# Ordering of the running-count reads in the edge ranking and slab building stage of a four-layer GNN kernel

A Trainium2 kernel in raw Bass, reviewed for correctness before it was run.

## The reference

~~~python
import numpy as np
import jax
import jax.numpy as jnp
def _softmax(x, axis=-1):
    return jax.nn.softmax(x, axis=axis)
def _gelu(x):
    return jax.nn.gelu(x, approximate=True)
def _silu(x):
    return jax.nn.silu(x)
def _sigmoid(x):
    return jax.nn.sigmoid(x)
def _layernorm(x, axis=-1, eps=1e-05):
    m = jnp.mean(x, axis=axis, keepdims=True)
    v = jnp.var(x, axis=axis, keepdims=True)
    return (x - m) / jnp.sqrt(v + eps)
def _scatter_add(tgt, idx, src, axis=0):
    return tgt.at[idx].add(src)
def _segment_sum(src, seg, n):
    return jax.ops.segment_sum(src, seg, n)
kernel_name = 'mk_gnn_preln_d4_gnn_r8_098d6d'
def setup_inputs(seed: int=0):
    np.random.seed(seed)
    _w = jnp.asarray
    def _rec_inputs():
        import jax
        import jax.numpy as jnp
        _gk = jax.random.key(seed)
        x = -0.000202 + 1 * jax.random.normal(jax.random.fold_in(_gk, 1), (6250, 64), jnp.float32)
        src = jax.random.randint(jax.random.fold_in(_gk, 2), (200000,), 0, 6250, jnp.int32)
        dst = jnp.minimum((6250 * jax.random.uniform(jax.random.fold_in(_gk, 3), (200000,)) ** 2.0).astype(jnp.int32), 49999)
        _o = jnp.argsort(dst, stable=True)
        src = src[_o]
        dst = dst[_o]
        edge_attr_32 = -5.16925e-05 + 1.00005 * jax.random.normal(jax.random.fold_in(_gk, 13), (200000, 32), jnp.float32)
        edge_attr_64 = -9.77346e-05 + 0.999888 * jax.random.normal(jax.random.fold_in(_gk, 14), (200000, 64), jnp.float32)
        edge_weight = jax.random.uniform(jax.random.fold_in(_gk, 16), (200000,), jnp.float32, 0.0, 0.999998)
        return (x, src, dst, edge_attr_32, edge_attr_64, edge_weight)
    x, src, dst, edge_attr_32, edge_attr_64, edge_weight = _rec_inputs()
    def _L0_gnn_setup():
        import jax, jax.numpy as jnp
        import numpy as np
        N_NODES = 12500
        N_EDGES = 400000
        EDGE_OUT = 32
        HID = 128
        NODE_OUT = 64
        N_GRAPHS = 16
        key = jax.random.key(seed)
        ks = jax.random.split(key, 9)
        x = jax.random.normal(ks[0], (N_NODES, 64), dtype=jnp.float32)
        edge_index = jax.random.randint(ks[1], (2, N_EDGES), 0, N_NODES, dtype=jnp.int64)
        edge_attr = jax.random.normal(ks[2], (N_EDGES, EDGE_OUT), dtype=jnp.float32)
        u = jax.random.normal(ks[3], (N_GRAPHS, 1), dtype=jnp.float32)
        batch = jnp.sort(jax.random.randint(ks[4], (N_NODES,), 0, N_GRAPHS, dtype=jnp.int64))
        d_in = 3 * EDGE_OUT + 1
        W1 = jax.random.normal(ks[5], (d_in, HID), dtype=jnp.float32) / np.sqrt(d_in)
        b1 = jnp.zeros((HID,), dtype=jnp.float32)
        W2 = jax.random.normal(ks[6], (HID, NODE_OUT), dtype=jnp.float32) / np.sqrt(HID)
        b2 = jnp.zeros((NODE_OUT,), dtype=jnp.float32)
        return {'x': x, 'edge_index': edge_index, 'edge_attr': edge_attr, 'u': u, 'batch': batch, 'W1': W1, 'b1': b1, 'W2': W2, 'b2': b2}
    _L0_gnn_all = _L0_gnn_setup()
    _L0_gnn_in = {k: v for k, v in _L0_gnn_all.items() if k in ('u', 'W1', 'b1', 'W2', 'b2')}
    del _L0_gnn_all
    def _L1_gnn_setup():
        import jax, jax.numpy as jnp
        import numpy as np
        N_NODES = 12500
        N_EDGES = 200000
        D_FEAT = 64
        EMB_DIM = 64
        def _norm_by_degree(x, degree):
            return x * jax.lax.rsqrt(jnp.maximum(degree.astype(x.dtype), 1.0))[:, None]
        key = jax.random.key(seed)
        k1, k2, k3, k4 = jax.random.split(key, 4)
        x = jax.random.normal(k1, (N_NODES, D_FEAT), dtype=jnp.float32)
        senders = jax.random.randint(k2, (N_EDGES,), 0, N_NODES, dtype=jnp.int32)
        receivers = jax.random.randint(k3, (N_EDGES,), 0, N_NODES, dtype=jnp.int32)
        W = jax.random.normal(k4, (2 * D_FEAT, EMB_DIM), dtype=jnp.float32) * (1.0 / np.sqrt(2 * D_FEAT))
        b = jnp.zeros((EMB_DIM,), dtype=jnp.float32)
        return {'x': x, 'senders': senders, 'receivers': receivers, 'W': W, 'b': b}
    _L1_gnn_all = _L1_gnn_setup()
    _L1_gnn_in = {k: v for k, v in _L1_gnn_all.items() if k in ('W', 'b')}
    del _L1_gnn_all
    def _L2_gnn_setup():
        import jax, jax.numpy as jnp
        import numpy as np
        N_NODES = 6250
        N_EDGES = 100000
        D_FEAT = 64
        key = jax.random.key(seed)
        k1, k2, k3 = jax.random.split(key, 3)
        x = jax.random.normal(k1, (N_NODES, D_FEAT), dtype=jnp.float32)
        edge_index = jax.random.randint(k2, (2, N_EDGES), 0, N_NODES, dtype=jnp.int64)
        edge_weight = jax.random.uniform(k3, (N_EDGES,), dtype=jnp.float32)
        eps = jnp.zeros((1,), dtype=jnp.float32)
        return {'x': x, 'edge_index': edge_index, 'edge_weight': edge_weight, 'eps': eps}
    _L2_gnn_all = _L2_gnn_setup()
    _L2_gnn_in = {k: v for k, v in _L2_gnn_all.items() if k in ('eps',)}
    del _L2_gnn_all
    def _L3_gnn_setup():
        import jax, jax.numpy as jnp
        import numpy as np
        N = 6250
        E = 100000
        H = 64
        R = 2
        def _gru_cell(x, h, w_ih, b_ih, w_hh, b_hh):
            gi = x @ w_ih.T + b_ih
            gh = h @ w_hh.T + b_hh
            i_r, i_z, i_n = jnp.split(gi, 3, axis=1)
            h_r, h_z, h_n = jnp.split(gh, 3, axis=1)
            r = jax.nn.sigmoid(i_r + h_r)
            z = jax.nn.sigmoid(i_z + h_z)
            n = jnp.tanh(i_n + r * h_n)
            return (1.0 - z) * n + z * h
        key = jax.random.key(seed)
        ks = jax.random.split(key, 10)
        s = 1.0 / np.sqrt(H)
        return {'hv': jax.random.normal(ks[0], (N, H), jnp.float32), 'he': jax.random.normal(ks[1], (E, H), jnp.float32), 'src': jax.random.randint(ks[2], (E,), 0, N, jnp.int32), 'dst': jax.random.randint(ks[3], (E,), 0, N, jnp.int32), 'w_msg': jax.random.uniform(ks[4], (R, 2 * H, 3 * H), jnp.float32, -s, s), 'b_msg': jax.random.uniform(ks[5], (R, 2 * H), jnp.float32, -s, s), 'w_ih': jax.random.uniform(ks[6], (R, 3 * H, 2 * H), jnp.float32, -s, s), 'w_hh': jax.random.uniform(ks[7], (R, 3 * H, H), jnp.float32, -s, s), 'b_ih': jax.random.uniform(ks[8], (R, 3 * H), jnp.float32, -s, s), 'b_hh': jax.random.uniform(ks[9], (R, 3 * H), jnp.float32, -s, s)}
    _L3_gnn_all = _L3_gnn_setup()
    _L3_gnn_in = {k: v for k, v in _L3_gnn_all.items() if k in ('w_msg', 'b_msg', 'w_ih', 'w_hh', 'b_ih', 'b_hh')}
    del _L3_gnn_all
    return {'x': x, 'src': src, 'dst': dst, 'edge_attr_32': edge_attr_32, 'edge_attr_64': edge_attr_64, 'edge_weight': edge_weight, 'L0_gnn_u': _L0_gnn_in['u'], 'L0_gnn_W1': _L0_gnn_in['W1'], 'L0_gnn_b1': _L0_gnn_in['b1'], 'L0_gnn_W2': _L0_gnn_in['W2'], 'L0_gnn_b2': _L0_gnn_in['b2'], 'L1_gnn_W': _L1_gnn_in['W'], 'L1_gnn_b': _L1_gnn_in['b'], 'L2_gnn_eps': _L2_gnn_in['eps'], 'L3_gnn_w_msg': _L3_gnn_in['w_msg'], 'L3_gnn_b_msg': _L3_gnn_in['b_msg'], 'L3_gnn_w_ih': _L3_gnn_in['w_ih'], 'L3_gnn_w_hh': _L3_gnn_in['w_hh'], 'L3_gnn_b_ih': _L3_gnn_in['b_ih'], 'L3_gnn_b_hh': _L3_gnn_in['b_hh']}
def reference(x, src, dst, edge_attr_32, edge_attr_64, edge_weight, L0_gnn_u, L0_gnn_W1, L0_gnn_b1, L0_gnn_W2, L0_gnn_b2, L1_gnn_W, L1_gnn_b, L2_gnn_eps, L3_gnn_w_msg, L3_gnn_b_msg, L3_gnn_w_ih, L3_gnn_w_hh, L3_gnn_b_ih, L3_gnn_b_hh):
    import jax
    import jax.numpy as jnp
    def _L0_gnn_ref(x, edge_index, edge_attr, u, batch, W1, b1, W2, b2):
        import jax, jax.numpy as jnp
        import numpy as np
        N_NODES = 12500
        N_EDGES = 400000
        EDGE_OUT = 32
        HID = 128
        NODE_OUT = 64
        N_GRAPHS = 16
        N = x.shape[0]
        row = edge_index[0]
        seg_sum = jax.ops.segment_sum(edge_attr, row, num_segments=N)
        seg_max = jax.ops.segment_max(edge_attr, row, num_segments=N)
        cnt = jax.ops.segment_sum(jnp.ones((edge_attr.shape[0], 1), edge_attr.dtype), row, num_segments=N)
        seg_mean = seg_sum / jnp.maximum(cnt, 1.0)
        seg_max = jnp.where(cnt > 0, seg_max, 0.0)
        h = jnp.concatenate([seg_sum, seg_max, seg_mean, u[batch]], axis=1)
        h = jax.nn.relu(h @ W1 + b1)
        return h @ W2 + b2
    def _L1_gnn_ref(x, senders, receivers, W, b):
        import jax, jax.numpy as jnp
        import numpy as np
        N_NODES = 12500
        N_EDGES = 200000
        D_FEAT = 64
        EMB_DIM = 64
        def _norm_by_degree(x, degree):
            return x * jax.lax.rsqrt(jnp.maximum(degree.astype(x.dtype), 1.0))[:, None]
        n = x.shape[0]
        all_nodes = jnp.arange(n, dtype=senders.dtype)
        s = jnp.concatenate([senders, all_nodes])
        r = jnp.concatenate([receivers, all_nodes])
        ones = jnp.ones_like(s)
        deg_s = jax.ops.segment_sum(ones, s, num_segments=n)
        deg_r = jax.ops.segment_sum(ones, r, num_segments=n)
        xn = _norm_by_degree(x, deg_s)
        summed = jax.ops.segment_sum(xn[s], r, num_segments=n)
        mean = summed / jnp.maximum(deg_r.astype(x.dtype), 1.0)[:, None]
        x_updated = _norm_by_degree(mean, deg_r)
        combined = jnp.concatenate([x, x_updated], axis=-1)
        return combined @ W + b
    def _L2_gnn_ref(x, edge_index, edge_weight, eps):
        import jax, jax.numpy as jnp
        import numpy as np
        N_NODES = 6250
        N_EDGES = 100000
        D_FEAT = 64
        row, col = (edge_index[0], edge_index[1])
        w = jnp.where(row != col, edge_weight, jnp.zeros_like(edge_weight))
        msgs = w[:, None] * x[col]
        agg = jax.ops.segment_sum(msgs, row, num_segments=x.shape[0])
        return (1.0 + eps[0]) * x + agg
    def _L3_gnn_ref(hv, he, src, dst, w_msg, b_msg, w_ih, w_hh, b_ih, b_hh):
        import jax, jax.numpy as jnp
        import numpy as np
        N = 6250
        E = 100000
        H = 64
        R = 2
        def _gru_cell(x, h, w_ih, b_ih, w_hh, b_hh):
            gi = x @ w_ih.T + b_ih
            gh = h @ w_hh.T + b_hh
            i_r, i_z, i_n = jnp.split(gi, 3, axis=1)
            h_r, h_z, h_n = jnp.split(gh, 3, axis=1)
            r = jax.nn.sigmoid(i_r + h_r)
            z = jax.nn.sigmoid(i_z + h_z)
            n = jnp.tanh(i_n + r * h_n)
            return (1.0 - z) * n + z * h
        n_nodes = hv.shape[0]
        for t in range(R):
            msg_in = jnp.concatenate([hv[dst], hv[src], he], axis=1)
            e_act = msg_in @ w_msg[t].T + b_msg[t]
            a = jax.ops.segment_sum(e_act, dst, num_segments=n_nodes)
            hv = _gru_cell(a, hv, w_ih[t], b_ih[t], w_hh[t], b_hh[t])
        return hv
    edge_index = jnp.stack([src, dst])
    batch0 = jnp.zeros((6250,), jnp.int32)
    h = jnp.maximum(_layernorm(x, axis=-1), 0.0)
    x = x + _L0_gnn_ref(h, edge_index, edge_attr_32, L0_gnn_u, batch0, L0_gnn_W1, L0_gnn_b1, L0_gnn_W2, L0_gnn_b2)
    h = jnp.maximum(_layernorm(x, axis=-1), 0.0)
    x = x + _L1_gnn_ref(h, src, dst, L1_gnn_W, L1_gnn_b)
    h = jnp.maximum(_layernorm(x, axis=-1), 0.0)
    x = x + _L2_gnn_ref(h, edge_index, edge_weight, L2_gnn_eps)
    h = jnp.maximum(_layernorm(x, axis=-1), 0.0)
    x = x + _L3_gnn_ref(h, edge_attr_64, src, dst, L3_gnn_w_msg, L3_gnn_b_msg, L3_gnn_w_ih, L3_gnn_w_hh, L3_gnn_b_ih, L3_gnn_b_hh)
    return x
_drawn_inputs = setup_inputs
def setup_inputs(seed=0):
    import zlib
    import numpy as np
    out = dict(_drawn_inputs(seed))
    spreads = {'L0_gnn_b1': (0.0, 0.1), 'L0_gnn_b2': (0.0, 0.1), 'L1_gnn_b': (0.0, 0.1)}
    factors = {'L3_gnn_w_hh': 3.446, 'L3_gnn_b_ih': 23.776, 'L3_gnn_b_hh': 26.227}
    for name, (base, spread) in spreads.items():
        noise = np.random.default_rng([zlib.crc32(name.encode()), seed]).standard_normal(out[name].shape)
        drawn = base * np.exp(spread * noise) if base else spread * noise
        out[name] = jnp.asarray(drawn.astype(out[name].dtype))
    for name, factor in factors.items():
        out[name] = (out[name] * factor).astype(out[name].dtype)
    return out
~~~

## The kernel before

This version failed with a data race:

~~~text
PsumBankConflict: PSUM bank conflict (core 0): DVE READ(running) and the earlier Activation READ(running) both use PSUM bank 3, partitions 0-31, and nothing orders them: the earlier instruction is Activation instruction #43 and engine DVE is only synchronized with Activation instructions through #39. Two engines may not access one 2048-byte PSUM bank within the same 32-partition quadrant at the same time, reads included and whether or not their bytes overlap (here partitions 0-127 on Activation and 0-127 on DVE): the bank is one single-ported RAM per partition and the hardware does not arbitrate. On trn2 the NEFF runs to completion and NRT reports TRAINIUM_NC_ERROR_TYPE_PSUM_COLLISION (NRT_EXEC_COMPLETED_WITH_ERR, code 1004), a colliding read can return corrupted data and a colliding Activation or DVE write is mostly dropped; measured for every pairing of a PE write, an Activation read or write and a DVE read or write in one block, clean across quadrants and across banks. Order the two with a semaphore wait, or put them on different banks. (neuron-cc's scheduler fences such pairs, in a pass concourse does not run; Tile serializes the accesses to each PSUM bank.)
Prior Instruction I-7556 : ACT Activation wait:S[running_ready_24]>=R[Activation_tmp_7523] out=[dt.float16@below_counts_set:[[784, 128], [1, 392]]] in=[dt.float32@running_set:[[441, 128], [1, 392]], 0, 0.125, 0] func=ActivationFunctionType.Copy  update:S[below_ready_25]++1
[cut]
~~~

Parts that the change does not touch are left out, as marked.

~~~python
from contextlib import ExitStack
import concourse.bass as bass
from concourse import mybir
from concourse.alu_op_type import AluOpType as ALU
F32 = mybir.dt.float32
BF16 = mybir.dt.bfloat16
FP16 = mybir.dt.float16
I32 = mybir.dt.int32
ACT = mybir.ActivationFunctionType
AX_X = mybir.AxisListType.X
PE, DVE, ACTE = mybir.EngineType.PE, mybir.EngineType.DVE, mybir.EngineType.Activation
SPE = mybir.EngineType.SP
P = 128
N = 6250
E = 200000
EP = 125
NT = E // EP
D = 64
DA = 32
HID = 128
HI = -(-N // P)
W = 8
KEYW = HI * W
NWIN = HI * P // W
WGRP = 2
SLOTS = 4
NB = HI
BW = P // W
HGRP = 16
TPAD = NT + WGRP
RG = 8
QUAD = 4
RJ = E // P
RTAIL = E - RJ * P
RT = RJ + 1
NG = -(-RT // RG)
RPAD = (NG + 2) * RG
GB = NG // HI
WT = NWIN // NG
CARRY = 1024.0
RSCALE = 1.0 / 8
ROW = DA + 3
TB = -(-NT // P)
TLAST = NT - (TB - 1) * P
KB = -(-NWIN // P)
GT = 16
SG = 2 * HI
ST = SG * GT
SBLK = -(-ST // P)
STAIL = ST - (SBLK - 1) * P
DUMMY = HI * P - 1
RING = 8
VT = 4
SW = 64
WB = P // SW
SHIFT = SW.bit_length() - 1
HUGE = 3.0e38
KEY_SCALE = 1.0 / 8
RANGES = "the ranges are worked out within the tiles"
class Scope(ExitStack):
# ... lines 61 to 65 left out
    def sb(self, name, shape, dt):
        return self.enter_context(self.nc.sbuf_tensor(name + self.turn, shape, dt))
    def ps(self, name, shape, dt=F32):
        return self.enter_context(self.nc.psum_tensor(name + self.turn, shape, dt))
    def sem(self, name):
        Scope.made += 1
        handle = self.nc.alloc_semaphore(f"{name}_{Scope.made}")
# ... lines 73 to 148 left out
                    last = nc.tensor.transpose(turned[0:EP, 4 * n + b // 4, (b % 4) * P:(b % 4) * P + rows],
                                               tile_f[0:rows, n, b, :], g["ident"][0:rows, 0:rows])
                last.then_inc(turned_ready, 1)
        @block.vector
        def _(dve):
            step = Serial(dve, dve_step)
            nc.vector.memset(raw_i[:, 0, RJ:RPAD], -1).then_inc(pads_ready, 1)
            nc.vector.memset(raw_i[:, 1, RJ:RPAD], 0).then_inc(pads_ready, 1)
            nc.vector.memset(raw_w[:, RJ:RPAD], 0.0).then_inc(pads_ready, 1)
            dve.wait_ge(loaded, 10 * 16)
            for n in range(2):
                nc.vector.tensor_copy(tile_f[:, n, 0:TB - 1, :], tile_i[:, n, 0:TB - 1, :]).then_inc(tiles_float, 1)
                nc.vector.tensor_copy(tile_f[0:TLAST, n, TB - 1, :],
                                      tile_i[0:TLAST, n, TB - 1, :]).then_inc(tiles_float, 1)
            dve.wait_ge(consts, 11)
            nc.vector.memset(g["zerob"][:, :], 0.0).then_inc(dve_step, 1)
            nc.vector.tensor_copy(g["identb"][:, :], g["ident"][:, :]).then_inc(dve_step, 1)
            nc.vector.tensor_copy(g["identh"][:, :], g["ident"][:, :]).then_inc(dve_step, 1)
            nc.vector.tensor_scalar(g["not_below"][:, :], g["below"][:, :], -1.0, None, ALU.add).then_inc(dve_step, 1)
            nc.vector.tensor_scalar(g["winbase"][:, :], count_i[:, :], 512.0, None, ALU.mult).then_inc(dve_step, 1)
            nc.vector.tensor_copy(g["sdw"][:, :, 0], raw_i[:, 0, :]).then_inc(dve_step, 1)
            nc.vector.tensor_copy(g["sdw"][:, :, 1], raw_i[:, 1, :]).then_inc(dve_step, 1)
            nc.vector.tensor_copy(g["sdw"][:, :, 2], raw_w[:, :]).then_inc(dve_step, 1)
            step.n = 8
            step(nc.vector.tensor_single_scalar(part_i[:, :], raw_i[:, 0, :], P - 1, ALU.bitwise_and))
            step(nc.vector.tensor_copy(g["lo"][:, :], part_i[:, :]))
            step(nc.vector.tensor_single_scalar(part_i[:, :], raw_i[:, 0, :], 7, ALU.arith_shift_right))
            step(nc.vector.tensor_copy(g["hi"][:, :], part_i[:, :]))
            step(nc.vector.tensor_copy(g["iota_rg"][:, :, :], g["iota"][:, 0:P].unsqueeze(2).broadcast_to([P, P, RG])))
            dve.wait_ge(tiles_float, 4)
            for op, c in ((ALU.min, 0), (ALU.max, 1)):
                step(nc.vector.tensor_reduce(g["span"][:, c, 0:TB - 1], tile_f[:, 1, 0:TB - 1, :], AX_X, op))
                step(nc.vector.tensor_reduce(g["span"][0:TLAST, c, TB - 1:TB], tile_f[0:TLAST, 1, TB - 1:TB, :],
                                             AX_X, op))
            for n in range(2):
                dve.wait_ge(turned_ready, n + 1)
                flat = turned[0:EP, 4 * n:4 * n + 4, :].rearrange("p a b -> p (a b)")
                if n:
                    step(nc.vector.tensor_copy(g["dkey"][:, 0:NT], flat[:, 0:NT]))
                step(nc.vector.tensor_copy(key_i[:, n, :], flat[:, 0:NT]))
            s_i, d_i, u_i, v_i = (key_i[:, n, :] for n in range(4))
            step(nc.vector.tensor_single_scalar(u_i, d_i, 3, ALU.arith_shift_right))
            step(nc.vector.tensor_single_scalar(v_i, d_i, W - 1, ALU.bitwise_and))
            step(nc.vector.tensor_single_scalar(d_i, s_i, 7, ALU.arith_shift_right))
            step(nc.vector.scalar_tensor_tensor(tile_w[:, :], d_i, float(W), v_i, ALU.mult, ALU.add))
            step(nc.vector.scalar_tensor_tensor(g["mkeys"][:, 0:NT], u_i, 512.0, tile_w[:, :], ALU.mult, ALU.add))
            step(nc.vector.tensor_single_scalar(v_i, s_i, P - 1, ALU.bitwise_and))
            step(nc.vector.tensor_scalar(g["lo_tiles"][:, 0:NT], v_i, KEY_SCALE, None, ALU.mult))
def one_hots(nc, g, out_lo, out_hi, n):
    def keys(x, width):
        return x[:, bass.ds(n * RG, RG)].unsqueeze(1).broadcast_to([P, width, RG])
    nc.vector.tensor_tensor(out_lo, g["iota_rg"][:, :, :], keys(g["lo"], P), ALU.is_equal)
    return nc.vector.tensor_tensor(out_hi, g["iota_rg"][:, 0:HI, :], keys(g["hi"], HI), ALU.is_equal)
def count_sources(nc, g):
    with Scope(nc) as s:
        oh_lo = s.sb("hist_lo", [P, 2, P, RG], BF16)
        oh_hi = s.sb("hist_hi", [P, 2, HI, RG], BF16)
        totals = s.sb("totals", [P, HI], F32)
        upto = s.sb("upto", [P, HI], F32)
        zeros = s.sb("zeros", [P, HI], F32)
        hist = s.ps("hist", [P, HI])
        sums = s.ps("sums", [P, 2, HI])
        oh_ready = s.sem("oh_ready")
        oh_used = s.sem("oh_used")
        sums_ready = s.sem("sums_ready")
        dve_step = s.sem("dve_step")
        block = s.block()
        @block.vector
        def _(dve):
            step = Serial(dve, dve_step)
            step(nc.vector.memset(zeros[:, :], 0.0))
            with dve.Fori(0, NG // 2) as i:
                for h in range(2):
                    dve.wait_ge(oh_used, 2 * i + h + 1)
                    one_hots(nc, g, oh_lo[:, h], oh_hi[:, h], 2 * i + h).then_inc(oh_ready, 1)
            dve.wait_ge(oh_used, NG + 2)
            step(nc.vector.tensor_copy(g["out_deg"][:, 0:HI], hist[:, :]))
            dve.wait_ge(sums_ready, 1)
            step(nc.vector.tensor_copy(totals[:, :], sums[:, 1, :]))
            step(nc.vector.tensor_tensor_scan(upto[:, :], totals[:, :], zeros[:, :], 0.0, ALU.add, ALU.add))
            step(nc.vector.tensor_tensor(upto[:, :], upto[:, :], totals[:, :], ALU.subtract))
            step(nc.vector.tensor_tensor(g["start"][:, 0:HI], sums[:, 0, :], upto[:, :], ALU.add))
        @block.tensor
        def _(pe):
            pe.sem_inc(oh_used, 2)
            nc.tensor.matmul(hist[:, :], g["zerob"][:, 0:P], g["zerob"][:, 0:HI], start=True, stop=True)
            with pe.Fori(0, NG // 2) as i:
                for h in range(2):
                    pe.wait_ge(oh_ready, 2 * i + h + 1)
                    for u in range(RG):
                        last = nc.tensor.matmul(hist[:, :], oh_lo[:, h, :, u], oh_hi[:, h, :, u], start=False,
                                                stop=True, skip_group_check=True)
                    last.then_inc(oh_used, 1)
            pe.wait_ge(dve_step, 2)
            nc.tensor.matmul(sums[:, 0, :], g["below"][:, :], g["out_deg"][:, 0:HI], start=True, stop=True)
            nc.tensor.matmul(sums[:, 1, :], g["ones"][:, :], g["out_deg"][:, 0:HI], start=True,
                             stop=True).then_inc(sums_ready, 1)
def rank_and_build(nc, g, edge_attr_32, sorted_rows, slabs):
    with Scope(nc) as s:
        oh_lo = s.sb("oh_lo", [P, 2, P, RG], FP16)
        oh_hi = s.sb("oh_hi", [P, 2, RG, HI], FP16)
        lo_rows = s.sb("lo_rows", [P, 2, RG, P], FP16)
        earlier = s.sb("earlier", [P, 2, RG, P], FP16)
        below_counts = s.sb("below_counts", [P, 2, RG, HI], FP16)
        base_hi = s.sb("base_hi", [P, 2, HI], FP16)
        base_lo = s.sb("base_lo", [P, 2, HI], FP16)
        carry = s.sb("base_carry", [P, HI], F32)
        start_i = s.sb("base_start_i", [P, HI], I32)
        start_k = s.sb("start_k", [P, HI], I32)
        picked = s.sb("picked", [P, RG, HI], F32)
        place = s.sb("place", [P, RG], F32)
        eights = s.sb("eights", [P, RG], F32)
        place_i = s.sb("place_i", [P, GB, RG], I32)
        rows = s.sb("rows", [P, GB, RG, ROW], F32)
        low = s.sb("low", [EP, SLOTS * P * WGRP], BF16)
        high = s.sb("high", [EP, SLOTS * WGRP * KEYW], BF16)
        window_keys = s.sb("window_keys", [EP, SLOTS * WGRP], FP16)
        iota_low = s.sb("iota_low", [P, P, WGRP], FP16)
        iota_high = s.sb("iota_high", [P, KEYW, WGRP], FP16)
        slab = s.sb("slab", [P, 2, HI, P], BF16)
        turned = s.ps("turned_lo", [P, RG, P], FP16)
        same = [s.ps(f"same{q}", [P, QUAD, P]) for q in range(2)]
        running = s.ps("running", [P, RG + 1, HI])
        count_rows = s.ps("count_rows", [P, RG, HI])
        part = [s.ps(f"part{b}", [P, HI, W]) for b in range(2)]
        oh_ready = s.sem("oh_ready")
        turned_ready = s.sem("turned_ready")
        lo_rows_ready = s.sem("lo_rows_ready")
        same_ready = s.sem("same_ready")
        earlier_ready = s.sem("earlier_ready")
        running_ready = s.sem("running_ready")
        below_ready = s.sem("below_ready")
        base_step = s.sem("base_step")
        base_ready = s.sem("base_ready")
        count_rows_ready = s.sem("count_rows_ready")
        picked_ready = s.sem("picked_ready")
        placed = s.sem("placed")
        places_ready = s.sem("places_ready")
        rows_ready = s.sem("rows_ready")
        rows_free = s.sem("rows_free")
        attr_in = [s.sem(f"attr_in{h}") for h in range(GB)]
        scattered = [s.sem(f"scattered{h}") for h in range(GB)]
        attr_rest = s.sem("attr_rest")
        iota_ready = s.sem("iota_ready")
        keys_ready = s.sem("keys_ready")
        made = s.sem("made")
        used = s.sem("used")
        copied = s.sem("copied")
        stored = s.sem("slab_stored")
        block = s.block()
        MOST = NWIN * NT
        attrs = edge_attr_32[0:RJ * P, :].rearrange("(p j) c -> p (j c)", p=P)
        FULL = NG - 1
        REST = RJ - FULL * RG
        @block.sync
        def _(sp):
            def group(i, h):
                n = i * GB + h
                sp.wait_ge(rows_free, n + 1)
                sp.dma_start(rows[:, h, :, 0:DA], attrs[:, bass.ds(n * (RG * DA), RG * DA)]
                             .rearrange("p (j c) -> p j c", c=DA)).then_inc(attr_in[h], 16)
            with sp.Fori(0, HI - 1) as i:
                for h in range(GB):
                    group(i, h)
            for h in range(GB - 1):
                group(HI - 1, h)
            sp.wait_ge(rows_free, FULL + 1)
            sp.dma_start(rows[:, GB - 1, 0:REST, 0:DA], attrs[:, FULL * RG * DA:RJ * DA]
                         .rearrange("p (j c) -> p j c", c=DA)).then_inc(attr_rest, 16)
            sp.wait_ge(attr_rest, 16)
            sp.dma_start(rows[0:RTAIL, GB - 1, REST, 0:DA], edge_attr_32[RJ * P:E, :]).then_inc(attr_in[GB - 1], 16)
        @block.gpsimd
        def _(pool):
            sent = [0] * GB
            pool.sem_inc(rows_free, GB)
            for n in range(NG):
                h = n % GB
                pool.wait_ge(places_ready, n + 1)
                pool.wait_ge(rows_ready, n + 1)
                for u in range(min(RG, RT - n * RG)):
                    last = P if n * RG + u < RJ else RTAIL
                    pool.indirect_dma_start(sorted_rows[:, :],
                                            bass.IndirectOffsetOnAxis(ap=place_i[0:last, h, u:u + 1], axis=0),
                                            rows[0:last, h, u, :], None).then_inc(scattered[h], 16)
                    sent[h] += 16
                if n:
                    pool.wait_ge(scattered[(n - 1) % GB], sent[(n - 1) % GB])
                    pool.sem_inc(rows_free, 1)
            pool.wait_ge(scattered[(NG - 1) % GB], sent[(NG - 1) % GB])
        @block.vector
        def _(dve):
            def one_hot(n, h):
                keys = slice(None), bass.ds(n * RG, RG)
                nc.vector.tensor_tensor(oh_lo[:, h], g["iota_rg"][:, :, :],
                                        g["lo"][keys].unsqueeze(1).broadcast_to([P, P, RG]), ALU.is_equal)
                nc.vector.tensor_tensor(oh_hi[:, h], g["iota"][:, 0:HI].unsqueeze(1).broadcast_to([P, RG, HI]),
                                        g["hi"][keys].unsqueeze(2).broadcast_to([P, RG, HI]), ALU.is_equal
                                        ).then_inc(oh_ready, 1)
            def move_base(n, h):
                total = running[:, RG, :]
                dve.wait_ge(running_ready, n + 1)
                dve.wait_ge(count_rows_ready, n + 1)
                nc.vector.tensor_scalar(carry[:, :], total, CARRY, CARRY * RSCALE, ALU.is_ge, ALU.mult
                                        ).then_inc(base_step, 1)
                dve.wait_ge(base_step, n + 1)
                nc.vector.tensor_tensor(base_hi[:, 1 - h, :], base_hi[:, h, :], carry[:, :], ALU.add)
                nc.vector.scalar_tensor_tensor(base_lo[:, 1 - h, :], carry[:, :], -1.0 / RSCALE, total, ALU.mult,
                                               ALU.add).then_inc(base_ready, 1)
            def pick(n, h, q):
                dve.wait_ge(count_rows_ready, n + 2)
                nc.vector.tensor_tensor(picked[:, :, :], count_rows[:, :, :], oh_hi[:, h], ALU.mult
                                        ).then_inc(picked_ready, 1)
                dve.wait_ge(picked_ready, n + 2)
                nc.vector.tensor_reduce(place[:, :], picked[:, :, :], AX_X, ALU.add).then_inc(placed, 1)
                dve.wait_ge(placed, n + 1)
                dve.wait_ge(rows_free, n + 1)
                nc.vector.tensor_tensor(place_i[:, q, :], place[:, :], eights[:, :], ALU.mult
                                        ).then_inc(places_ready, 1)
            def window(n, j, before, offset):
                base = g["winbase"][0:EP, bass.ds(n * WT + j, 1)].broadcast_to([EP, WGRP])
                with dve.Fori(before[j], before[j + 1]) as v:
                    t = nc.s_assert_within(v * WGRP - offset[j], 0, NT, skip_runtime_bounds_check_because=RANGES)
                    slot = v & (SLOTS - 1)
                    keys = window_keys[:, bass.ds(slot * WGRP, WGRP)]
                    dve.wait_ge(used, v + 1)
                    nc.vector.tensor_tensor(keys, g["mkeys"][:, bass.ds(t, WGRP)], base, ALU.subtract
                                            ).then_inc(keys_ready, 1)
                    nc.vector.tensor_tensor(
                        low[:, bass.ds(slot * (P * WGRP), P * WGRP)].rearrange("p (a b) -> p a b", b=WGRP),
                        iota_low[0:EP, :, :],
                        g["lo_tiles"][:, bass.ds(t, WGRP)].unsqueeze(1).broadcast_to([EP, P, WGRP]), ALU.is_equal)
                    dve.wait_ge(keys_ready, v + 1)
                    nc.vector.tensor_tensor(
                        high[:, bass.ds(slot * (WGRP * KEYW), WGRP * KEYW)].rearrange("p (a b) -> p a b", b=WGRP),
                        iota_high[0:EP, :, :], keys.unsqueeze(1).broadcast_to([EP, KEYW, WGRP]), ALU.is_equal
                    ).then_inc(made, 1)
            nc.vector.tensor_scalar(iota_low[:, :, :], g["iota"][:, 0:P].unsqueeze(2).broadcast_to([P, P, WGRP]),
                                    KEY_SCALE, None, ALU.mult).then_inc(iota_ready, 1)
            nc.vector.tensor_copy(iota_high[:, :, :], g["iota"][:, 0:KEYW].unsqueeze(2).broadcast_to([P, KEYW, WGRP])
                                  ).then_inc(iota_ready, 1)
            nc.vector.memset(eights[:, :], 1.0 / RSCALE).then_inc(iota_ready, 1)
            nc.vector.tensor_copy(start_i[:, :], g["start"][:, 0:HI]).then_inc(iota_ready, 1)
            dve.wait_ge(iota_ready, 4)
            nc.vector.tensor_single_scalar(start_k[:, :], start_i[:, :], 10, ALU.arith_shift_right
                                           ).then_inc(iota_ready, 1)
            dve.wait_ge(iota_ready, 5)
            nc.vector.tensor_scalar(base_hi[:, 0, :], start_k[:, :], CARRY * RSCALE, None, ALU.mult)
            nc.vector.scalar_tensor_tensor(base_lo[:, 0, :], start_k[:, :], -CARRY, g["start"][:, 0:HI], ALU.mult,
                                           ALU.add).then_inc(base_ready, 1)
            dve.sem_inc(picked_ready, 1)
            for n in range(2):
                one_hot(n, n)
            with dve.Fori(0, HI) as i:
                for q in range(GB):
                    n, h = i * GB + q, q % 2
                    before, offset = load_ranges(nc, g["win_table"], DVE, n * WT, WT, MOST)
                    window(n, 0, before, offset)
                    move_base(n, h)
                    window(n, 1, before, offset)
                    pick(n, h, q)
                    one_hot(n + 2, h)
                    window(n, 2, before, offset)
                    window(n, 3, before, offset)
        @block.scalar
        def _(act):
            def turn_lo(n, h, first=False):
                act.wait_ge(turned_ready, n + 1)
                if not first:
                    act.wait_ge(count_rows_ready, n)
                nc.scalar.copy(lo_rows[:, h], turned[:, :, :]).then_inc(lo_rows_ready, 1)
            def mask(n, h):
                act.wait_ge(same_ready, n + 1)
                for q in range(2):
                    last = nc.scalar.activation(earlier[:, h, q * QUAD:(q + 1) * QUAD, :], same[q][:, :, :], ACT.Relu,
                                                scale=RSCALE)
                last.then_inc(earlier_ready, 1)
            def take_counts(n, h):
                act.wait_ge(running_ready, n + 1)
                nc.scalar.activation(below_counts[:, h], running[:, 0:RG, :], ACT.Copy, scale=RSCALE
                                     ).then_inc(below_ready, 1)
            def window(i, q, j, before):
                k = q * WT + j
                act.wait_ge(used, before[j + 1] + SLOTS)
                nc.scalar.copy(slab[:, bass.ds(i & 1, 1), :, k * W:(k + 1) * W].rearrange("p a h c -> p (a h) c"),
                               part[j % 2][:, :, :]).then_inc(copied, 1)
            act.sem_inc(stored, 16)
            act.sem_inc(count_rows_ready, 1)
            turn_lo(0, 0, True)
            mask(0, 0)
            take_counts(0, 0)
            with act.Fori(0, HI) as i:
                for q in range(GB):
                    n, h = i * GB + q, q % 2
                    before, _ = load_ranges(nc, g["win_table"], ACTE, n * WT, WT, MOST)
                    act.wait_ge(attr_in[q], i * 16 + 16)
                    nc.scalar.copy(rows[:, q, :, DA:ROW], g["sdw"][:, bass.ds(n * RG, RG), :]).then_inc(rows_ready, 1)
                    window(i, q, 0, before)
                    turn_lo(n + 1, 1 - h)
                    window(i, q, 1, before)
                    mask(n + 1, 1 - h)
                    window(i, q, 2, before)
                    take_counts(n + 1, 1 - h)
                    window(i, q, 3, before)
                act.wait_ge(stored, i * 16 + 16)
                act.wait_ge(copied, i * BW + BW + 2)
                act.dma_start(slabs[bass.ds(i, 1), :, :].rearrange("a p c -> p (a c)"),
                              slab[:, bass.ds(i & 1, 1), :, :].rearrange("p a h c -> p (a h c)")).then_inc(stored, 16)
            act.wait_ge(stored, HI * 16 + 16)
        @block.tensor
        def _(pe):
            def turn(n, h, first=False):
                pe.wait_ge(oh_ready, n + 1)
                if not first:
                    pe.wait_ge(lo_rows_ready, n)
                for u in range(RG):
                    last = nc.tensor.transpose(turned[:, u, :], oh_lo[:, h, :, u], g["identh"][:, :])
                last.then_inc(turned_ready, 1)
            def compare(n, h, first=False):
                pe.wait_ge(lo_rows_ready, n + 1)
                if not first:
                    pe.wait_ge(earlier_ready, n)
                for q in range(2):
                    nc.tensor.matmul(same[q][:, :, :], g["identh"][:, :],
                                     g["not_below"][:, :].unsqueeze(1).broadcast_to([P, QUAD, P]), start=True, stop=True)
                    for u in range(QUAD):
                        x = lo_rows[:, h, q * QUAD + u, :]
                        last = nc.tensor.matmul(same[q][:, u, :], x, x, start=False, stop=True, skip_group_check=True)
                last.then_inc(same_ready, 1)
            def run(n, h, first=False):
                pe.wait_ge(base_ready, n + 1)
                if not first:
                    pe.wait_ge(below_ready, n)
                nc.tensor.matmul(running[:, :, :], g["identh"][:, :],
                                 base_lo[:, h, :].unsqueeze(1).broadcast_to([P, RG + 1, HI]), start=True, stop=True)
                for u in range(RG):
                    last = nc.tensor.matmul(running[:, u + 1:RG + 1, :], oh_lo[:, h, :, u],
                                            oh_hi[:, h, u, :].unsqueeze(1).broadcast_to([P, RG - u, HI]),
                                            start=False, stop=True, skip_group_check=True)
                last.then_inc(running_ready, 1)
            def look_up(n, h):
                pe.wait_ge(below_ready, n + 1)
                pe.wait_ge(earlier_ready, n + 1)
                pe.wait_ge(picked_ready, n + 1)
                for u in range(RG):
                    out = count_rows[:, u, :]
                    nc.tensor.matmul(out, lo_rows[:, h, u, :], below_counts[:, h, u, :], start=True, stop=False)
                    nc.tensor.matmul(out, lo_rows[:, h, u, :], base_hi[:, h, :], start=False, stop=False)
                    last = nc.tensor.matmul(out, earlier[:, h, u, :], oh_hi[:, h, u, :], start=False, stop=True)
                last.then_inc(count_rows_ready, 1)
            def window(n, j, before):
                out = part[j % 2][:, :, :].rearrange("p a b -> p (a b)")
                pe.wait_ge(copied, n * WT + j + 1)
                nc.tensor.matmul(out, g["zerob"][0:EP, 0:P], g["zerob"][0:EP, 0:KEYW], start=True, stop=True)
                with pe.Fori(before[j], before[j + 1]) as v:
                    slot = v & (SLOTS - 1)
                    pe.wait_ge(made, v + 1)
                    for k in range(WGRP):
                        last = nc.tensor.matmul(out, low[:, bass.DynSlice(slot * (P * WGRP) + k, P, WGRP)],
                                                high[:, bass.DynSlice(slot * (WGRP * KEYW) + k, KEYW, WGRP)],
                                                start=False, stop=True, skip_group_check=True)
                    last.then_inc(used, 1)
            pe.sem_inc(used, SLOTS)
            pe.sem_inc(copied, 2)
            turn(0, 0, True)
            compare(0, 0, True)
            run(0, 0, True)
            with pe.Fori(0, HI) as i:
                for q in range(GB):
                    n, h = i * GB + q, q % 2
                    before, _ = load_ranges(nc, g["win_table"], PE, n * WT, WT, MOST)
                    look_up(n, h)
                    window(n, 0, before)
                    turn(n + 1, 1 - h)
                    window(n, 1, before)
                    compare(n + 1, 1 - h)
                    window(n, 2, before)
                    run(n + 1, 1 - h)
                    window(n, 3, before)
def scan_sorted(nc, g, sorted_rows, scanned, carries):
    J = 160
    STEPS = NT // J
    with Scope(nc) as s:
        rows = [s.sb(f"scan_rows{b}", [EP, J, ROW], F32) for b in range(2)]
        out = [s.sb(f"scan_out{b}", [EP, J, 2 * DA], F32) for b in range(2)]
        cap = s.sb("cap", [EP, J], F32)
        same_src = s.sb("same_src", [EP, J], F32)
        differs = s.sb("differs", [EP, J], F32)
        last_key = s.sb("last_key", [EP, 1], F32)
        carry = s.sb("carry", [EP, 2 * DA], F32)
        state = s.sb("state", [2 * DA, EP], F32)
        turned_carry = s.sb("turned_carry", [2 * DA, EP], F32)
        key_row = s.sb("key_row", [2 * DA, EP], F32)
        keep = s.sb("keep", [2 * DA, EP], F32)
        keep_cap = s.sb("keep_cap", [DA, EP], F32)
        carry_in = s.sb("carry_in", [EP, 2 * DA], F32)
        ps_carry = s.ps("ps_carry", [2 * DA, EP])
        ps_key = s.ps("ps_key", [2 * DA, EP])
        ps_in = s.ps("ps_in", [EP, 2 * DA])
        rows_in = [s.sem(f"rows_in{b}") for b in range(2)]
        rows_out = [s.sem(f"rows_out{b}") for b in range(2)]
        dve_step = s.sem("dve_step")
# ... lines 550 to 621 left out
def kept_sorted(nc, ctx, g):
    for name in ("src_sorted", "dst_sorted", "w_sorted"):
        g[name] = ctx.enter_context(nc.sbuf_tensor(name, [EP, NT], F32))
# ... lines 625 to 659 left out
def find_ranges(nc, g, scratch):
    Q = KB + 1
    ROWLEN = Q * P
# ... lines 663 to 772 left out
def sum_over_sources(nc, turn, slabs, parts, sums):
    DEPTH = 4
    PART = 3 * D + 1
    LOOPS, LEFT = divmod(NB, DEPTH)
# ... lines 777 to 860 left out
def edge_statistics_layer(nc, g, scanned, carries, sorted_keys, x_in, u, w1, b1, w2, b2):
    NF = 3 * DA
    with Scope(nc) as s:
# ... lines 864 to 900 left out
        CH = -(-HI // 4)
        OC = -(-HI // 8)
        KQ = -(-SBLK // 4)
# ... lines 904 to 1045 left out
def kept(nc, ctx, g):
# ... lines 1047 to 1055 left out
    ):
        g[name] = ctx.enter_context(nc.sbuf_tensor(name, shape, dt))
def kept_to_rank(nc, ctx, g):
    for name, shape, dt in (("winbase", [P, NWIN], F32), ("mkeys", [EP, TPAD], F32), ("lo_tiles", [EP, TPAD], BF16),
                            ("sdw", [P, RPAD, 3], F32), ("lo", [P, RPAD], FP16), ("hi", [P, RPAD], FP16),
                            ("iota_rg", [P, P, RG], FP16)):
        g[name] = ctx.enter_context(nc.sbuf_tensor(name, shape, dt))
# ... lines 1063 to 1092 left out
def convolution_layer(nc, g, slabs, w, b):
    CH = -(-HI // 4)
# ... lines 1095 to 1179 left out
def sum_messages(nc, g, table, agg, edge_attr_64):
    MOST = NB * NT
    HALF = HGRP // 2
    with Scope(nc) as s:
# ... lines 1184 to 1206 left out
        LANDED = 16 * GT
        FREE = GT * RING + VT
# ... lines 1209 to 1356 left out
def turn_weights(nc, g, w_msg, b_msg, w_ih, w_hh, b_ih, b_hh, weights):
    with Scope(nc) as s:
# ... lines 1359 to 1369 left out
        G = 2 * D
# ... lines 1371 to 1419 left out
def gated_update(nc, g, t, h, sums, w_ds, we, w_in, w_hid):
    CH = -(-HI // 4)
    PAIRS = -(-HI // 2)
# ... lines 1423 to 1606 left out
def gnn_kernel(nc, x, src, dst, edge_attr_32, edge_attr_64, edge_weight, u, w1, b1, w2, b2, conv_w, conv_b, eps,
# ... lines 1608 to 1610 left out
    slabs = nc.dram_tensor("slabs", [NB, P, HI * P], BF16)
    scratch = nc.dram_tensor("range_rows", [2, KB + 1, P], F32)
    sorted_rows = nc.dram_tensor("sorted_rows", [E, ROW], F32)
    scanned = nc.dram_tensor("scanned", [E, D], F32)
    carries = nc.dram_tensor("carries", [EP, D], F32)
    table = nc.dram_tensor("feature_table", [HI * P, D], F32)
    sorted_keys = nc.dram_tensor("sorted_keys", [3, ST * P], F32)
    with ExitStack() as ctx:
# ... lines 1619 to 1632 left out
        g["attr_sum"] = ctx.enter_context(nc.sbuf_tensor("attr_sum", [P, NB * (D + 1)], F32))
        weighted_layer(nc, g, table, eps, edge_attr_64)
        gated_layer(nc, g, slabs, w_msg, b_msg, w_ih, w_hh, b_ih, b_hh, out)
_INS = ['x', 'src', 'dst', 'edge_attr_32', 'edge_attr_64', 'edge_weight', 'L0_gnn_u', 'L0_gnn_W1', 'L0_gnn_b1',
        'L0_gnn_W2', 'L0_gnn_b2', 'L1_gnn_W', 'L1_gnn_b', 'L2_gnn_eps', 'L3_gnn_w_msg', 'L3_gnn_b_msg',
        'L3_gnn_w_ih', 'L3_gnn_w_hh', 'L3_gnn_b_ih', 'L3_gnn_b_hh']
_OUTS = [((N, D), 'float32')]
def kernel(**inputs):
# ... lines 1641 to 1646 left out
    for name in _INS:
        a = _np.ascontiguousarray(inputs[name])
        arrays[f"in_{name}_dram"] = a
        args.append(nc.dram_tensor(f"in_{name}_dram", a.shape, _mybir.dt.from_np(a.dtype), kind="ExternalInput").ap())
    for i, (shape, dtype) in enumerate(_OUTS):
        dt = _mybir.dt.from_np(_np.dtype(dtype))
        args.append(nc.dram_tensor(f"out_{i}_dram", shape, dt, kind="ExternalOutput").ap())
# ... lines 1654 to 1657 left out
~~~

## The change

The ranking stage gives every edge its place in a source-sorted order, eight edge columns at a time, while the same loop builds the slabs of source-by-destination counts. PE accumulates running counts per node in the PSUM tensor `running`. The scalar engine takes the eight prefix slices as `below_counts`, and the vector engine takes the ninth slice as the next group's base, split into `base_hi` and `base_lo`. The change makes `move_base` start once the scalar engine has finished its copy of the same bank, by waiting on `below_ready` in place of `running_ready`.

~~~diff
--- before.py
+++ after.py
@@ -345,9 +345,9 @@
                                         g["hi"][keys].unsqueeze(2).broadcast_to([P, RG, HI]), ALU.is_equal
                                         ).then_inc(oh_ready, 1)
             def move_base(n, h):
                 total = running[:, RG, :]
-                dve.wait_ge(running_ready, n + 1)
+                dve.wait_ge(below_ready, n + 1)
                 dve.wait_ge(count_rows_ready, n + 1)
                 nc.vector.tensor_scalar(carry[:, :], total, CARRY, CARRY * RSCALE, ALU.is_ge, ALU.mult
                                         ).then_inc(base_step, 1)
                 dve.wait_ge(base_step, n + 1)
~~~

## The check

The check is the build for the chip, then a run in the instruction-level simulator with its race detector on. The run must end, and the outputs must be finite and agree with the reference within bounds. The ways it can end:

A. it passes
B. a data race: two accesses to the same memory (SBUF, PSUM or DRAM) that nothing orders, a PSUM bank conflict among them
C. a semaphore race: a wait that different increments can meet, or an increment or clear that is not ordered with a wait and can change what the wait sees
D. deadlock or hang: instructions wait on each other for ever, whether the build finds the cycle, the simulator stops, or the run times out
E. NaN or inf turns up in an output or on the way
F. wrong values: finite, but they differ from the reference by more than the check allows
G. a read of memory that was never written or still holds another tile's data, or an access out of bounds
H. the build refuses the kernel: no space, an operand or instruction that the hardware rules do not allow, or a check of the builder such as low-precision accumulation
I. the chip stops the program with an error

## The review, before the run

**`running`, the bank in the report.** PE writes it in `run`, ACT reads it in `take_counts`, and DVE reads it twice in `move_base`.
- ACT then DVE: `take_counts(n)` raises `below_ready` to n+1, and DVE now has `dve.wait_ge(below_ready, n + 1)`. The reported pair, `take_counts(4)` and `move_base(4)`, is ordered directly.
- PE then DVE: `running_ready` is no longer waited on by DVE, but ACT waits for it before the copy that raises `below_ready`. The order is transitive. The old report shows the detector follows such chains: there DVE is synchronized with ACT through #39, a slab copy that it reaches only through PE (`copied`, then `used`).
- DVE then PE: `run(n+1)` waits `base_ready` n+2. That is one initial increment plus one per `move_base`, raised by the last DVE read.
- DVE then ACT: `take_counts(n+1)` follows `run(n+1)`, so it is ordered too.

**Deadlock from the new wait.** This place deserves the most suspicion.
- `move_base(n)` comes after DVE's `window(n,0)`. `take_counts(n)` sits in ACT's trip n-1, after slab window (n-1,2) and `mask(n)`.
- It needs `run(n)`, which needs `move_base(n-1)` and `one_hot(n)`, both issued earlier on DVE.
- ACT's slab window (n-1,2) needs `used` from windows that DVE has already issued.
- PE's window (n-1,3) has index 4n-1 and needs `copied` >= 4n, which is 4n-2 copies, up to window (n-1,1). ACT makes that copy before `take_counts(n)`.
- `look_up(n)` on PE, ahead of PE's window (n,0), already waited for `below_ready` n+1. The new edge therefore asks nothing new of a long window.
- For n = 0 the copy is in ACT's prologue. No cycle found.

**Counts.** `below_ready` has one incrementer, once per n for 0 to 196. DVE waits up to 196 and PE up to 196. `count_rows_ready` starts with ACT's increment, and `look_up(0)` waits for a later ACT instruction, so the two incrementers are ordered.

**Other PSUM banks.** The seven tensors are each at most 2048 bytes.
- `turned`: PE and ACT, ordered by `lo_rows_ready`.
- `same`: PE and ACT, ordered by `earlier_ready`.
- `count_rows`: PE and DVE, ordered by `picked_ready`.
- `part`: PE and ACT, ordered by `copied` and `used`.
- No other bank here is shared by ACT and DVE.

**SBUF reuse.**
- `base_hi[1-h]` and `base_lo[1-h]` are overwritten after `count_rows_ready` n+1, when `look_up(n-1)` is done.
- `oh_lo` and `oh_hi` are refilled after `pick(n)` has seen `look_up(n)` finish.
- `lo_rows`, `earlier` and `below_counts` are each rewritten only after PE's `look_up` two groups back.
- `place_i` and `rows` are held by `rows_free`; `slab` by `stored`.

**Accumulation.** `running` and `same` open with a full-width `start=True` and then accumulate. Each `count_rows` group closes before the next `start=True` clears the bank's bits, as the Trainium skill's PSUM page requires.

**Numerics.** `base_lo` stays below 1024 and a group adds at most 1024, so totals stay below 2048 and fit fp16 exactly. `base_hi` is a multiple of 128 up to about 25000, also exact. `below_counts` is an integer divided by 8. The product with `eights` restores an integer place. The change alters no arithmetic.

**Least trusted.** The earlier run stopped near the fifth group, so later trips and later layers are not shown to work by that run. Windows 782 and 783 hold no node below 6250. With an empty range, ACT's wait on `used` would not cover PE's clearing matmul into `part`. The range code is not shown. The bound `0, NT` and the padding `TPAD = NT + WGRP` suggest that at least one group is always run. This part is unchanged.

A 0.83, B 0.07, C 0.01, D 0.02, E 0.01, F 0.03, G 0.01, H 0.01, I 0.01.

Forecast: A.

## The result

The version produced NaN or inf.

~~~text
NonfiniteError: window_keys has 49000 nonfinite elements, 50%
~~~

## The repair

A later version passed the same check. Against the failing version:

~~~diff
--- before.py
+++ after.py
@@ -159,19 +159,19 @@
             for n in range(2):
                 nc.vector.tensor_copy(tile_f[:, n, 0:TB - 1, :], tile_i[:, n, 0:TB - 1, :]).then_inc(tiles_float, 1)
                 nc.vector.tensor_copy(tile_f[0:TLAST, n, TB - 1, :],
                                       tile_i[0:TLAST, n, TB - 1, :]).then_inc(tiles_float, 1)
             dve.wait_ge(consts, 11)
             nc.vector.memset(g["zerob"][:, :], 0.0).then_inc(dve_step, 1)
             nc.vector.tensor_copy(g["identb"][:, :], g["ident"][:, :]).then_inc(dve_step, 1)
             nc.vector.tensor_copy(g["identh"][:, :], g["ident"][:, :]).then_inc(dve_step, 1)
             nc.vector.tensor_scalar(g["not_below"][:, :], g["below"][:, :], -1.0, None, ALU.add).then_inc(dve_step, 1)
-            nc.vector.tensor_scalar(g["winbase"][:, :], count_i[:, :], 512.0, None, ALU.mult).then_inc(dve_step, 1)
+            nc.vector.tensor_scalar(g["winbase"][:, :], count_i[:, :], 512.0 * KEY_SCALE, None, ALU.mult).then_inc(dve_step, 1)
             nc.vector.tensor_copy(g["sdw"][:, :, 0], raw_i[:, 0, :]).then_inc(dve_step, 1)
             nc.vector.tensor_copy(g["sdw"][:, :, 1], raw_i[:, 1, :]).then_inc(dve_step, 1)
             nc.vector.tensor_copy(g["sdw"][:, :, 2], raw_w[:, :]).then_inc(dve_step, 1)
             step.n = 8
             step(nc.vector.tensor_single_scalar(part_i[:, :], raw_i[:, 0, :], P - 1, ALU.bitwise_and))
             step(nc.vector.tensor_copy(g["lo"][:, :], part_i[:, :]))
             step(nc.vector.tensor_single_scalar(part_i[:, :], raw_i[:, 0, :], 7, ALU.arith_shift_right))
             step(nc.vector.tensor_copy(g["hi"][:, :], part_i[:, :]))
             step(nc.vector.tensor_copy(g["iota_rg"][:, :, :], g["iota"][:, 0:P].unsqueeze(2).broadcast_to([P, P, RG])))
@@ -186,18 +186,19 @@
                 if n:
                     step(nc.vector.tensor_copy(g["dkey"][:, 0:NT], flat[:, 0:NT]))
                 step(nc.vector.tensor_copy(key_i[:, n, :], flat[:, 0:NT]))
             s_i, d_i, u_i, v_i = (key_i[:, n, :] for n in range(4))
             step(nc.vector.tensor_single_scalar(u_i, d_i, 3, ALU.arith_shift_right))
             step(nc.vector.tensor_single_scalar(v_i, d_i, W - 1, ALU.bitwise_and))
             step(nc.vector.tensor_single_scalar(d_i, s_i, 7, ALU.arith_shift_right))
             step(nc.vector.scalar_tensor_tensor(tile_w[:, :], d_i, float(W), v_i, ALU.mult, ALU.add))
             step(nc.vector.scalar_tensor_tensor(g["mkeys"][:, 0:NT], u_i, 512.0, tile_w[:, :], ALU.mult, ALU.add))
+            step(nc.vector.tensor_scalar(g["mkeys"][:, 0:NT], g["mkeys"][:, 0:NT], KEY_SCALE, None, ALU.mult))
             step(nc.vector.tensor_single_scalar(v_i, s_i, P - 1, ALU.bitwise_and))
             step(nc.vector.tensor_scalar(g["lo_tiles"][:, 0:NT], v_i, KEY_SCALE, None, ALU.mult))
 def one_hots(nc, g, out_lo, out_hi, n):
     def keys(x, width):
         return x[:, bass.ds(n * RG, RG)].unsqueeze(1).broadcast_to([P, width, RG])
     nc.vector.tensor_tensor(out_lo, g["iota_rg"][:, :, :], keys(g["lo"], P), ALU.is_equal)
     return nc.vector.tensor_tensor(out_hi, g["iota_rg"][:, 0:HI, :], keys(g["hi"], HI), ALU.is_equal)
 def count_sources(nc, g):
     with Scope(nc) as s:
@@ -378,20 +379,20 @@
                         iota_low[0:EP, :, :],
                         g["lo_tiles"][:, bass.ds(t, WGRP)].unsqueeze(1).broadcast_to([EP, P, WGRP]), ALU.is_equal)
                     dve.wait_ge(keys_ready, v + 1)
                     nc.vector.tensor_tensor(
                         high[:, bass.ds(slot * (WGRP * KEYW), WGRP * KEYW)].rearrange("p (a b) -> p a b", b=WGRP),
                         iota_high[0:EP, :, :], keys.unsqueeze(1).broadcast_to([EP, KEYW, WGRP]), ALU.is_equal
                     ).then_inc(made, 1)
             nc.vector.tensor_scalar(iota_low[:, :, :], g["iota"][:, 0:P].unsqueeze(2).broadcast_to([P, P, WGRP]),
                                     KEY_SCALE, None, ALU.mult).then_inc(iota_ready, 1)
-            nc.vector.tensor_copy(iota_high[:, :, :], g["iota"][:, 0:KEYW].unsqueeze(2).broadcast_to([P, KEYW, WGRP])
-                                  ).then_inc(iota_ready, 1)
+            nc.vector.tensor_scalar(iota_high[:, :, :], g["iota"][:, 0:KEYW].unsqueeze(2).broadcast_to([P, KEYW, WGRP]),
+                                    KEY_SCALE, None, ALU.mult).then_inc(iota_ready, 1)
             nc.vector.memset(eights[:, :], 1.0 / RSCALE).then_inc(iota_ready, 1)
             nc.vector.tensor_copy(start_i[:, :], g["start"][:, 0:HI]).then_inc(iota_ready, 1)
             dve.wait_ge(iota_ready, 4)
             nc.vector.tensor_single_scalar(start_k[:, :], start_i[:, :], 10, ALU.arith_shift_right
                                            ).then_inc(iota_ready, 1)
             dve.wait_ge(iota_ready, 5)
             nc.vector.tensor_scalar(base_hi[:, 0, :], start_k[:, :], CARRY * RSCALE, None, ALU.mult)
             nc.vector.scalar_tensor_tensor(base_lo[:, 0, :], start_k[:, :], -CARRY, g["start"][:, 0:HI], ALU.mult,
                                            ALU.add).then_inc(base_ready, 1)
~~~

## Which parts matter

Each of these was run through the same check:

- only the part of the repair at lines 168 to 168 (from `nc.vector.tensor_scalar(g["winbase"][:, :], count_i[:, :], 512.0, None`) of the failing version: produced NaN or inf, as before
- only the part of the repair at lines 195 to 195 (from `step(nc.vector.tensor_single_scalar(v_i, s_i, P - 1, ALU.bitwise_and))`) of the failing version: produced NaN or inf, as before
- only the part of the repair at lines 387 to 388 (from `nc.vector.tensor_copy(iota_high[:, :, :], g["iota"][:, 0:KEYW].unsquee`) of the failing version: produced NaN or inf, as before
- the repair without its part at lines 168 to 168 (from `nc.vector.tensor_scalar(g["winbase"][:, :], count_i[:, :], 512.0, None`) of the failing version: produced NaN or inf, as before
- the repair without its part at lines 195 to 195 (from `step(nc.vector.tensor_single_scalar(v_i, s_i, P - 1, ALU.bitwise_and))`) of the failing version: produced NaN or inf, as before
- the repair without its part at lines 387 to 388 (from `nc.vector.tensor_copy(iota_high[:, :, :], g["iota"][:, 0:KEYW].unsquee`) of the failing version: gave wrong values ("output 0 (6250, 64): relative error 8.617e-02 (under 2e-2 is asked for); farthest at (267, 54): 27.395917892456055 for 32.05527877807617")

## Why

**The fault.** `window_keys` is declared FP16, and `window` writes it with `nc.vector.tensor_tensor(keys, g["mkeys"][:, bass.ds(t, WGRP)], base, ALU.subtract`. Both operands are FP32. `mkeys` is `u_i * 512 + tile_w`, where u is dst >> 3. For dst up to 6249, u is at most 781 and a key at most 781 × 512 + 391 = 400263. `winbase` is 512 times the window number, up to 783 × 512 = 400896. FP16 ends at 65504, so a column 128 or more windows from the current window (128 × 512 = 65536) can become an infinity.

**The count.** The whole of `window_keys` is 125 × 8 = 1000 elements, so 49000 cannot be a count over that tensor. The `high` compare reads `keys.unsqueeze(1).broadcast_to([EP, KEYW, WGRP])`, which is 125 × 392 × 2 = 98000 elements. Half is 49000 = 125 × 392, which fits one of the two columns being nonfinite in all 125 partitions and the other finite.

**Which column.** This is inference. Tiles are sorted by dst. By the reference's dst = 6250·u², density is lowest at the top, about 128 edges per window of eight nodes against 125 per tile, so neighbouring real tiles lie a few windows apart. The natural exception is the padding past `NT`, which `TPAD = NT + WGRP` provides. With t = NT − 1 the group pairs the last tile, key near 512 × 781, with a padding column. The padding's value is left out. A small one, such as 0 or −1, gives about −399872 and overflows. Padding never written is unlikely: the repair scales only `0:NT` and would have left it unwritten.

**The repair.** It divides the comparison by eight.
- `winbase` becomes 64 per window, at most 783 × 64 = 50112. `mkeys` becomes at most 50032.875. Differences of real keys then fit FP16 for any window, and small padding does too.
- `iota_high` is scaled to match, so equality still finds the same columns. Its values, up to 391/8 = 48.875, are exact in FP16, and a key of a later window is at least 64.

**What the part runs decide.** All three edits are needed. Scaling only `winbase` or only `mkeys` makes the terms differ by about 448u, which overflows for real tiles from about u = 147. That matches the NaN or inf of both single runs, and of both runs that leave one of these two edits out. Scaling only `iota_high` leaves the subtraction as it was. Leaving `iota_high` unscaled removes the overflow but compares key/8 with whole numbers, hence the relative error of 8.617e-02.

**Cure or silence.** The repair truly removes the overflow. Yet an infinity equals no entry of `iota_high`, so the selected columns would be the same before and after. It mainly meets the finiteness check and keeps the keys in range.

**Unrelated.** `dve.wait_ge(below_ready, n + 1)` has no part in this. The repaired version keeps it and passes. The subtraction is unchanged from the earlier version, which stopped on the bank conflict first.

**Not settled.** The padding's value, the window in which it happened, and whether the single-part runs stopped at the same instruction.

## On a chip

Probably only the checker objects: by the code, an infinite key goes only into `ALU.is_equal` against finite `iota_high`, where it should match nothing, just as a finite key from a far window would. This rests on the code and ordinary comparison rules; nothing shown states how the chip converts an out-of-range result to FP16, and no chip run is shown.

## The review in hindsight

The review missed the fault and gave E 0.01. Its synchronisation argument for `running` held: the bank conflict was not reported again, and the repaired version passes with that wait in place.

The gap is in the numerics paragraph, which ends, correctly, "The change alters no arithmetic." It checked `base_lo`, `base_hi`, `below_counts` and the product with `eights`, and left out `window_keys`, an FP16 tensor in the same loop. It left this arithmetic, which the change did not touch, unchecked, although the earlier run had stopped on a bank conflict near the start of that loop.

The needed lines are printed: `window_keys` as FP16, `winbase` multiplied by 512.0, `mkeys` with `u_i, 512.0`, and the constants that give `NWIN` = 784. Those give operands near 400000 going into a format that ends at 65504. The main question left is whether a group can hold a column far from its window.

The "Least trusted" paragraph came close. It quoted `TPAD = NT + WGRP`, the bound `0, NT` and the last windows, but used them only for an empty range and a PSUM ordering. Asking what the subtraction gives when column t + 1 is padding in a window near 781 would have pointed to a likely overflow. The padding's value is in lines left out, so the certainty of the result was not available, only the risk.

## What to carry to other kernels

When a fix removes an early stop, work out the ranges of every narrow tensor in the loops that now run to the end, not only of those near the edit. For each FP16 result of an FP32 subtraction, take the largest operands and ask whether any element, padding columns included, can lie far from the base. Scaling such a key means scaling every term compared with it, and checking that the scaled values still compare exactly in the narrow format: here each run that scaled only part of them ended in NaN or inf, or in wrong values.
